# A change to a kernel

A Trainium2 kernel in raw Bass. Each change is traced through the code before it is run; then its result is given, and at the end why.

## The inputs

From the reference program:

~~~python
kernel_name = 'mk_seq_postln_d1_jaxref_r4_667b9b'
~~~

The reference program's inputs, by name, type and shape:

~~~text
L0_attn_hidden_states: float32 [4, 2048, 256]
L0_attn_Wq: float32 [256, 256]
L0_attn_Wk: float32 [256, 256]
L0_attn_Wv: float32 [256, 256]
L0_attn_Wb: float32 [4, 256]
L0_attn_conv_q: float32 [256, 4]
L0_attn_conv_k: float32 [256, 4]
L0_attn_conv_v: float32 [256, 4]
L0_attn_fir_s: float32 [4, 64, 3]
L0_attn_fir_m: float32 [4, 64, 15]
L0_attn_fir_l: float32 [4, 64, 63]
L0_attn_gate_w: float32 [4, 5, 256]
L0_attn_gate_b: float32 [4, 5]
L0_attn_log_temp: float32 [4, 1]
L0_attn_eps_param: float32 [4, 1]
L0_attn_norm_w: float32 [64]
L0_attn_Wo: float32 [256, 256]
L0_ffn_w1_w: float32 [1024, 256]
L0_ffn_w1_s: float32 [1024]
L0_ffn_w2_w: float32 [1024, 256]
L0_ffn_w2_s: float32 [1024]
L0_ffn_h1_w: float32 [1024, 1024]
L0_ffn_h1_s: float32 [1024]
L0_ffn_h2_w: float32 [1024, 1024]
L0_ffn_h2_s: float32 [1024]
L0_ffn_w3_w: float32 [256, 1024]
L0_ffn_w3_s: float32 [256]
~~~

## The kernel

This version passes the check below. Parts that the changes do not touch are left out, as marked.

~~~python
import concourse.bass as bass
from concourse import mybir
from contextlib import ExitStack
f32 = mybir.dt.float32
f32r = mybir.dt.float32r
i32 = mybir.dt.int32
ALU = mybir.AluOpType
ACT = mybir.ActivationFunctionType
AX = mybir.AxisListType
P = 128
BATCH, SEQ, D, HEADS = 4, 2048, 256, 4
DK = D // HEADS
KT = D // P
STEPS = SEQ // P
TOK = BATCH * P
CONV = 4
HALO = CONV - 1
XW = P + HALO
FIRS = (3, 15, 63)
NF = len(FIRS)
WIN = 64
FIRPAD = 3 * WIN
FCH = 4
TCH = 8
NTOE = 3
SHORT = (64 + 1 - FIRS[1]) // 16 * 16
CH = 32
NQ = P // CH
BH = BATCH * KT
NS = 2 * BH
GRP = STEPS * NS
SLOTS = GRP * NQ // P
PARTS = 4
# ... lines 34 to 42 stand in the diff
NGATE = HEADS * 5
NRAW = NGATE + HEADS + HEADS
LN_EPS = 1e-5
L2_EPS = 1e-6
C_ID, C_ATT, C_SEL, C_END = 0, P, P + P // 2, P + P // 2 + 2
HALVES = (slice(0, P // 2), slice(P // 2, P))
W1, W2, H1, H2, W3 = 0, KT * HID, 2 * KT * HID, 2 * KT * HID + HT * HID, 2 * KT * HID + 2 * HT * HID
W_END = W3 + HT * D
HC = 2 * CH
GB = BATCH // 2
GK = GB * KT
GS = 2 * GK
GROUPS = 2 * STEPS
RING = 4
WCH = W_END // GROUPS
class Stage:
    def __init__(self, nc, sems):
        self.nc, self.ctx, self.sems = nc, ExitStack(), sems
    def sb(self, name, shape, dt=f32):
        return self.ctx.enter_context(self.nc.sbuf_tensor(name, shape, dt))
    def ps(self, name, shape):
        return self.ctx.enter_context(self.nc.psum_tensor(name, shape, f32))
    def sem(self, name):
        return self.sems.enter_context(self.nc.semaphore(name))
    def pair(self, name):
        return [self.sem(f"{name}{i}") for i in range(2)]
def row(ap, t):
    names = [f"a{i}" for i in range(len(ap.shape) - 1)]
# ... lines 71 to 75 left out
def blocks_in(queue, io, keep, t):
    c = t // PART_STEPS
    if c >= 2 and t % PART_STEPS == 0:
        queue.wait_ge(keep["tri_in"][c % 2], c // 2 * 16 * NQ * PART_STEPS)
    for q in range(NQ):
        first = q // 2 * PGRP + t * NS % PGRP
        queue.dma_start(keep["tri"][first:first + NS, c * PSLOTS + q % 2, :, :],
                        io["kk_s"][q * CH:q * CH + CH, t * NS:t * NS + NS, q * CH:q * CH + CH].rearrange("i n j -> n i j")
                        ).then_inc(keep["tri_in"][c % 2], 16)
def blocks_there(engine, keep, c):
    engine.wait_ge(keep["tri_in"][c % 2], (c // 2 + 1) * 16 * NQ * PART_STEPS)
class Substitution:
    def __init__(self, engine, keep, part, outer):
        self.engine, self.slots = engine, slice(part * PSLOTS, part * PSLOTS + PSLOTS)
        self.tri, self.outer = keep["tri"][:, self.slots, :, :], outer
        self.gamT, self.neg_gamT = keep["gamT"][:, self.slots, :], keep["neg_gamT"][:, self.slots, :]
    def scaled_columns(self):
        for r in range(0, CH, 8):
            g = self.neg_gamT[:, :, 0:r + 8]
            g = bass.AP(tensor=g.tensor, offset=g.offset, ap=[g.ap[0], g.ap[1], [0, 8], g.ap[2]])
            last = self.engine.tensor_tensor(self.tri[:, :, r:r + 8, 0:r + 8], self.tri[:, :, r:r + 8, 0:r + 8], g, ALU.mult)
        return last
    def products(self, j):
        return self.outer[:, 0:PSLOTS * (CH - 1 - j) * j].rearrange("p (s i c) -> p s i c", s=PSLOTS, c=j)
    def outer_product(self, j):
        row = self.tri[:, :, j, 0:j]
        row = bass.AP(tensor=row.tensor, offset=row.offset, ap=[row.ap[0], row.ap[1], [0, CH - 1 - j], row.ap[2]])
        return self.engine.tensor_tensor(self.products(j), bcast(self.tri[:, :, j + 1:CH, j], j), row, ALU.mult)
    def update(self, j):
        below = self.tri[:, :, j + 1:CH, 0:j]
        return self.engine.tensor_tensor(below, below, self.products(j), ALU.add)
    def scaled_rows(self):
        return self.engine.tensor_tensor(self.tri, self.tri, bcast(self.gamT, CH), ALU.mult)
    def zero_above(self):
        for i in range(CH - 1):
            last = self.engine.memset(self.tri[:, :, i, i + 1:CH], 0.0)
        return last
    def ones_on_diagonal(self):
        return self.engine.memset(self.tri.rearrange("p s i j -> p s (i j)")[:, :, 0:CH * CH:CH + 1], 1.0)
def project(nc, sems, io, keep):
    st = Stage(nc, sems)
    with st.ctx:
        w_qkv = st.sb("w_qkv", [P, KT, 3 * D])
        w_gate = st.sb("w_gate", [P, KT, NGATE + HEADS])
        taps = st.sb("taps", [P, 3 * KT, CONV])
        zero = st.sb("zero", [WIN, HEADS, BATCH * DK])
        xt = [st.sb(f"xt{i}", [P, KT, BATCH, XW]) for i in range(2)]
        acc = [st.sb(f"acc{i}", [P, BATCH, P]) for i in range(3)]
        yT = [st.sb(f"yT{i}", [P, 3 * KT, TOK]) for i in range(2)]
        sq = st.sb("sq", [P, KT, TOK])
        ktok = [st.sb(f"ktok{i}", [P, BATCH, D]) for i in range(2)]
        vtok = [st.sb(f"vtok{i}", [P, HEADS, BATCH, DK]) for i in range(2)]
        sqk = st.sb("sqk", [P, BATCH, D])
        NE = PART_STEPS * BATCH
        ebeta, half0, ssk0 = (st.sb(n, [P, NE, HEADS]) for n in ("ebeta", "half0", "ssk0"))
        gam0 = st.sb("gam0", [P, 2 * PART_STEPS, 2, GK])
        lg0, mx0 = st.sb("lg0", [P, NE, HEADS, 5]), st.sb("mx0", [P, NE * HEADS])
        win0, toe, prm, itemp, eps, slope = (keep[n] for n in ("win0", "toe", "prm", "itemp", "eps", "slope"))
        NT = STEPS * BATCH
        proj = [st.ps(f"proj{i}", [P, BATCH, 2 * P]) for i in range(2)]
# ... lines 136 to 142 stand in the diff
        ident, headsel = const[:, C_ID:C_ID + P], const[:, C_SEL:C_SEL + 2]
        loaded, prm_in, itemp_done, to_exp0 = (st.sem(f"p1_{n}") for n in ("loaded", "prm_in", "itemp_done", "to_exp0"))
        zeroed = st.sem("p1_zeroed")
        zero_stored = st.sem("p1_zero_stored")
        xt_ready = st.pair("p1_xt_ready")
        proj_ready, tap_done = st.sem("p1_proj_ready"), st.sem("p1_tap_done")
        conv_step, conv_done, silu_done = st.sem("p1_conv_step"), st.sem("p1_conv_done"), st.sem("p1_silu_done")
        sq_done, sqk_done, kk_summed = st.sem("p1_sq_done"), st.sem("p1_sqk_done"), st.sem("p1_kk_summed")
        kk_stored = st.pair("p1_kk_stored")
        exp0_done, gam0_link, gam0_done, gam0_turned, gam0_out = (
            st.sem(f"p1_{n}") for n in ("exp0_done", "gam0_link", "gam0_done", "gam0_turned", "gam0_out"))
        kk_ready, ktok_ready, vtok_ready, small_ready = (st.sem(f"p1_{n}_ready") for n in ("kk", "ktok", "vtok", "small"))
        kk_out, ktok_out, vtok_out, small_out = (st.sem(f"p1_{n}_out") for n in ("kk", "ktok", "vtok", "small"))
        qk_stored, k_stored, v_stored = (st.pair(f"p1_{n}_stored") for n in ("qk", "k", "v"))
        NL = 4
        CB = 3 * KT
        with nc.Block() as block:
            @block.sync
            def _(sp):
                sp.dma_start(const[:, :], io["const"]).then_inc(loaded, 16)
                sp.dma_start(w_qkv[:, :, :], io["w_qkv"]).then_inc(loaded, 16)
                sp.dma_start(w_gate[:, :, :], io["w_gate"]).then_inc(loaded, 16)
                sp.dma_start(taps[:, :, :], io["taps"]).then_inc(loaded, 16)
                src = io["prm"]
                sp.dma_start(keep["prm"][:, :], bass.AP(tensor=src.tensor, offset=0, ap=[[0, P], [1, NGATE + 2 * HEADS]])
                             ).then_inc(prm_in, 16)
                def load(t, p):
                    sp.dma_start(xt[p][:, :, :, :], row(io["xt"], t)).then_inc(xt_ready[p], 16)
                def store(t, p, more):
# ... lines 172 to 179 left out
                    sp.wait_ge(ktok_out, n)
# ... lines 181 to 194 left out
                for first in range(0, GRP, WIN):
                    for q in range(1, NQ, 2):
                        sp.dma_start(io["f_s"][first:first + WIN, q, :, :].rearrange("n i j -> n (i j)"),
                                     zero[:, :, :].rearrange("p h d -> p (h d)")).then_inc(zero_stored, 16)
                for t in range(STEPS):
                    store(t, t % 2, t + 2 < STEPS)
                for p in range(2):
                    sp.wait_ge(qk_stored[p], 8 * STEPS)
                    sp.wait_ge(k_stored[p], 8 * STEPS + 16)
                    sp.wait_ge(v_stored[p], 64 * (STEPS // 2) + 16 * (1 - p))
                sp.wait_ge(zero_stored, 16 + 16 * (GRP // WIN) * (NQ // 2))
                sp.wait_ge(prm_in, 16)
                for p in range(2):
                    sp.wait_ge(kk_stored[p], 8 * STEPS + 16)
            @block.tensor
            def _(pe):
                pe.wait_ge(loaded, 16 * NL)
                def products(t, p, cb):
                    pe.wait_ge(conv_done, t * CB + cb + 1)
                    for half in range(2):
                        for k in range(KT):
                            last = nc.tensor.matmul(
                                proj[cb % 2][:, 2 * half:2 * half + 2, 0:XW], w_qkv[:, k, cb * P:cb * P + P],
                                xt[p][:, k, 2 * half:2 * half + 2, :], start=(k == 0), stop=(k == KT - 1))
                    last.then_inc(proj_ready, 1)
                def turn(src):
                    for b in range(BATCH):
                        for hh in range(KT):
                            last = nc.tensor.transpose(tok[:, b, hh * P:hh * P + P], src(hh, b), ident)
                    return last
                def keys(t, p):
# ... lines 226 to 239 stand in the diff
                        pe.wait_ge(kk_out, t * 4 + 2)
                    for j in range(4):
                        s = first * 2 + j
                        b, hh = s // KT, s % KT
                        for par in range(2):
                            kt = yT[p][64 * par:64 * par + DK, KT + hh, b * P:b * P + P]
                            last = nc.tensor.matmul(side[par][:, j * P:j * P + P], kt, kt, start=True, stop=True)
                            if j == 3:
                                last.then_inc(kk_ready, 1)
                def small(t, p):
                    pe.wait_ge(kk_out, t * 4 + 4)
                    for b in range(BATCH):
                        for k in range(KT):
                            for out in HALVES:
                                nc.tensor.matmul(gates[out, b, :], xt[p][:, k, b, HALO + out.start:HALO + out.stop], w_gate[:, k, :],
                                                 start=(k == 0), stop=(k == KT - 1))
                    pe.wait_ge(sq_done, t + 1)
                    for hh in range(KT):
                        for b in range(BATCH):
                            for out in HALVES:
# ... lines 260 to 268 stand in the diff
                    pe.wait_ge(xt_ready[p], n * 16 + 16)
                    for cb in range(CB):
                        products(t, p, cb)
                        if follow and cb in after:
                            after[cb](t - 1, 1 - p)
                for t in range(STEPS):
                    step(t, t % 2, t // 2, t > 0)
                for piece in after.values():
                    piece(STEPS - 1, 1)
            @block.scalar
            def _(act):
                for n in range(NTOE):
                    toeplitz(act, io, keep, n)
                act.wait_ge(prm_in, 16)
                nc.scalar.activation(itemp[:, :], prm[:, NGATE:NGATE + HEADS], ACT.Exp, scale=-1.0).then_inc(itemp_done, 1)
                act.wait_ge(loaded, 16 * NL)
                def silu(t, p, cb):
# ... lines 286 to 298 stand in the diff
                    nc.scalar.activation(ktok[p][:, :, :], tok[:, :, :], ACT.Copy).then_inc(ktok_out, 1)
                    act.wait_ge(kk_stored[p], n * 16 + 16)
                    squared_out(t, p, 0)
                def squared_out(t, p, first):
                    for g in range(first, first + 2):
                        act.wait_ge(kk_ready, t * 4 + g + 1)
                        c = g * 4
                        nc.scalar.activation(kfull[p][:, c:c + 4, :], side[g % 2][:, :].rearrange("p (s n) -> p s n", n=P),
                                             ACT.Copy).then_inc(kk_out, 1)
                def step(t, p, n, follow, fresh):
                    for cb in range(CB):
                        act.wait_ge(proj_ready, t * CB + cb + 1)
                        if cb >= 3:
                            act.wait_ge(silu_done, t * CB + cb - 2)
                        nc.scalar.activation(acc[cb % 3][:, :, :], proj[cb % 2][:, :, HALO:XW], ACT.Copy,
                                             scale=taps[:, cb, HALO:CONV]).then_inc(tap_done, 1)
                        if follow and cb == 0:
# ... lines 316 to 321 stand in the diff
                                act.wait_ge(sq_done, t - 1)
                                act.wait_ge(vtok_ready, t - 1)
                            silu(t, p, cb - 1)
                    silu(t, p, CB - 1)
                    act.wait_ge(silu_done, t * CB + CB)
                for p in range(2):
                    act.sem_inc(k_stored[p], 16)
                    act.sem_inc(kk_stored[p], 16)
                step(0, 0, 0, False, True)
                for t in range(1, STEPS):
                    step(t, t % 2, (t - 1) // 2, True, t < 2)
                    if t % PART_STEPS == 0:
                        c = t // PART_STEPS - 1
                        act.wait_ge(small_out, t + 1)
                        if c:
                            act.wait_ge(gam0_done, c)
                        nc.scalar.activation(ebeta[:, :, :], raw[:, c * NE:c * NE + NE, NGATE:NGATE + HEADS], ACT.Exp,
                                             scale=-1.0).then_inc(exp0_done, 1)
                        act.wait_ge(to_exp0, c + 1)
                        nc.scalar.activation(lg0[:, :, :, :], lg0[:, :, :, :], ACT.Exp).then_inc(exp0_done, 1)
                keys_out(STEPS - 1, 1, STEPS // 2 - 1)
                squared_out(STEPS - 1, 1, 2)
            @block.vector
            def _(dve):
                dve.wait_ge(loaded, 16 * NL)
                dve.wait_ge(prm_in, 16)
                dve.sem_inc(conv_done, 2)
                dve.sem_inc(small_out, 1)
# ... lines 350 to 353 left out
                def convolution(t, cb):
                    dve.wait_ge(tap_done, t * CB + cb + 1)
                    for j in range(HALO):
                        if j:
                            dve.wait_ge(conv_step, (t * CB + cb) * (HALO - 1) + j)
                        nc.vector.scalar_tensor_tensor(
                            out=acc[cb % 3][:, :, :], in0=proj[cb % 2][:, :, j:j + P], scalar=taps[:, cb, j:j + 1],
                            in1=acc[cb % 3][:, :, :], op0=ALU.mult, op1=ALU.add,
# ... lines 362 to 366 left out
                def values_out(t, p, n):
                    dve.wait_ge(vtok_ready, t + 1)
                    dve.wait_ge(v_stored[p], n * 64 + 16)
                    nc.vector.tensor_copy(vtok[p][:, :, :, :].rearrange("p h b d -> p b h d"),
                                          tok[:, :, :].rearrange("p b (h d) -> p b h d", d=DK)).then_inc(vtok_out, 1)
# ... lines 372 to 381 left out
                def first_logits(c):
# ... lines 383 to 386 left out
                    dve.wait_ge(small_out, (c + 1) * PART_STEPS + 1)
# ... lines 388 to 391 left out
                def first_scales(c):
                    dve.wait_ge(kk_summed, (c + 1) * PART_STEPS + 2)
                    nc.vector.tensor_scalar(ssk0[:, :, :].rearrange("p (t b) h -> p t (b h)", b=BATCH),
                                            kk[:, c * PART_STEPS:(c + 1) * PART_STEPS, :], L2_EPS, None, ALU.add)
# ... lines 396 to 399 left out
                    if c:
                        dve.wait_ge(gam0_turned, c)
                    by_matrix(nc, gam0, half0[:, :, :]).then_inc(gam0_done, 1)
                def step(t, p, n, follow):
                    for cb in range(CB):
                        convolution(t, cb)
                        if follow and cb == 2:
                            small_copies(t - 1)
                        if follow and cb == 4:
                            values_out(t - 1, 1 - p, n)
                step(0, 0, 0, False)
                for t in range(1, STEPS):
                    step(t, t % 2, (t - 1) // 2, True)
                    if t % PART_STEPS == 0:
                        first_logits(t // PART_STEPS - 1)
                        first_scales(t // PART_STEPS - 1)
                    if t % PART_STEPS == 1 and t > 1:
                        first_shares(t // PART_STEPS - 1)
                small_copies(STEPS - 1)
                values_out(STEPS - 1, 1, STEPS // 2 - 1)
            @block.gpsimd
            def _(pool):
                nc.gpsimd.memset(zero[:, :, :], 0.0).then_inc(zeroed, 1)
                nc.gpsimd.memset(win0[0:WIN, 0:BATCH, :], 0.0)
                for i in range(NTOE):
                    nc.gpsimd.memset(toe[i][0:SHORT, 0:NF - 1, :, :], 0.0).then_inc(keep["toe_zero"], 1)
                pool.sem_inc(sqk_done, 2)
                def squares(t, p):
                    pool.wait_ge(small_ready, t)
                    pool.wait_ge(silu_done, t * CB + KT)
                    nc.gpsimd.tensor_tensor(sq[:, :, :], yT[p][:, 0:KT, :], yT[p][:, 0:KT, :],
                                            ALU.mult).then_inc(sq_done, 1)
                def key_squares(t, p):
                    pool.wait_ge(ktok_out, t + 1)
                    pool.wait_ge(kk_summed, t + 2)
                    nc.gpsimd.tensor_tensor(sqk[:, :, :], ktok[p][:, :, :], ktok[p][:, :, :], ALU.mult).then_inc(sqk_done, 1)
                pool.wait_ge(loaded, 16 * NL)
                for t in range(STEPS + 1):
                    if t < STEPS:
# ... lines 439 to 448 stand in the diff
                            pool.wait_ge(keep["sub_link"], c * SUB_LINKS + 2)
                            sub.ones_on_diagonal()
# ... lines 451 to 461 stand in the diff
        pool.wait_ge(keep["sub_link"], c * SUB_LINKS + 2 * j)
        sub.outer_product(j).then_inc(keep["sub_link"], 1)
        pool.wait_ge(keep["sub_link"], c * SUB_LINKS + 2 * j + 1)
        sub.update(j).then_inc(keep["sub_link"], 1)
def early_rows(pool, sub, keep, c):
    pool.wait_ge(keep["sub_link"], (c + 1) * SUB_LINKS)
    sub.scaled_rows().then_inc(keep["inv_done"][0], 1)
def gate_logits(nc, link, keep, lg, mx, rows):
    temp = bcast(bcast_mid(keep["itemp"][:, :], rows.stop - rows.start), 5)
    link(nc.vector.tensor_tensor(lg[:, :, :, :].rearrange("p t h f -> p t (h f)"), keep["raw"][:, rows, 0:NGATE],
                                 bcast_mid(keep["prm"][:, 0:NGATE], rows.stop - rows.start), ALU.add))
    link(nc.vector.tensor_tensor(lg[:, :, :, :], lg[:, :, :, :], temp, ALU.mult))
    lgf = lg[:, :, :, :].rearrange("p t h f -> p (t h) f")
    link(nc.vector.tensor_reduce(mx[:, :], lgf, AX.X, ALU.max))
    return nc.vector.tensor_tensor(lgf, lgf, bcast(mx[:, :], 5), ALU.subtract)
def gate_shares(nc, link, keep, lg, mx, rows):
    n = rows.stop - rows.start
    lgf = lg[:, :, :, :].rearrange("p t h f -> p (t h) f")
    link(nc.vector.tensor_reduce(mx[:, :], lgf, AX.X, ALU.add))
    link(nc.vector.reciprocal(mx[:, :], mx[:, :]))
    by_head = mx[:, :].rearrange("p (t h) -> p t h", h=HEADS)
    link(nc.vector.tensor_tensor(by_head, by_head, bcast_mid(keep["slope"][:, :], n), ALU.mult))
    link(nc.vector.tensor_tensor(lgf, lgf, bcast(mx[:, :], 5), ALU.mult))
    return nc.vector.tensor_tensor(keep["pw"][:, :, :, rows].rearrange("p h f t -> p t h f"), lg[:, :, :, :],
                                   bcast(bcast_mid(keep["eps"][:, :], n), 5), ALU.add)
def toeplitz(act, io, keep, n):
    toe, toe_in = keep["toe"][n % NTOE], keep["toe_in"][n % NTOE]
    act.dma_start(toe[:, NF - 1, :, :], io["toe_long"][n]).then_inc(toe_in, 16)
    act.dma_start(toe[SHORT:, 0:NF - 1, :, :], io["toe_short"][n]).then_inc(toe_in, 16)
def by_matrix(nc, gam, half):
    for par in range(2):
        last = nc.vector.tensor_copy(gam[:, :, par, :],
                                     half.rearrange("p (v b) (k r) -> p v r (b k)", v=2 * PART_STEPS, r=2)[:, :, par, :])
    return last
def turn_scales(nc, out, gam, ident):
    for rows in HALVES:
        last = nc.tensor.matmul(out[rows, :], gam[rows, :, :, :].rearrange("p t r s -> p (t r s)"), ident[rows, rows],
                                start=True, stop=True)
    return last
def weights_fir(nc, sems, io, keep):
    st = Stage(nc, sems)
    with st.ctx:
        half = st.sb("half", [P, PART_STEPS * BATCH, HEADS])
        lg = st.sb("lg", [P, PART_STEPS * BATCH, HEADS, 5])
        mx = st.sb("mx", [P, PART_STEPS * BATCH * HEADS])
        beta = st.sb("beta", [P, PART_STEPS * BATCH, HEADS])
        ssk = st.sb("ssk", [P, STEPS * BATCH, HEADS])
        rq = st.sb("rq", [P, STEPS * BATCH, HEADS])
        gam = st.sb("gam", [P, 2 * PART_STEPS, 2, GK])
# ... lines 511 to 522 left out
        ident = const[:, C_ID:C_ID + P]
# ... lines 524 to 528 left out
        gam_ps = gam_bank[:, 0:PGRP]
# ... lines 530 to 534 left out
        LAST = slice((PARTS - 1) * PART_STEPS * BATCH, STEPS * BATCH)
        def inverses_there(engine, c):
            if c < PARTS - 1:
                engine.wait_ge(keep["inv_done"][0], c + 1)
            else:
                engine.wait_ge(keep["inv_done"][1], 1)
        exps, roots = st.sem("p2_exps"), st.sem("p2_roots")
        chain, to_exp, to_root, pw_done = st.sem("p2_chain"), st.sem("p2_to_exp"), st.sem("p2_to_root"), st.sem("p2_pw_done")
        gam_done, gam_turned, upper_zero = st.sem("p2_gam_done"), st.sem("p2_gam_turned"), st.sem("p2_upper_zero")
        inv_stored, turned = st.sem("p2_inv_stored"), st.sem("p2_turned")
        turned_stored = st.pair("p2_turned_stored")
        tables_turned, tables_out = st.sem("p2_tables_turned"), st.sem("p2_tables_out")
        win_in = st.pair("p2_win_in")
        conv_ready, weighed, two_done = st.sem("p2_conv_ready"), st.sem("p2_weighed"), st.sem("p2_two_done")
        mixed_done, mixed_stored = st.sem("p2_mixed_done"), st.pair("p2_mixed_stored")
        columns_scaled, above_zero = st.sem("p2_columns_scaled"), st.sem("p2_above_zero")
        with nc.Block() as block:
            @block.sync
            def _(sp):
                def windows(h, i):
                    e, t = i // BATCH, i % BATCH * (STEPS // BATCH)
                    steps = slice(t, t + STEPS // BATCH)
                    after = slice(t + 1, t + 1 + STEPS // BATCH)
                    parts = [(slice(0, P), slice(0, P), after)] if e else [
                        (slice(0, WIN), slice(WIN, P), steps), (slice(WIN, P), slice(0, WIN), after)]
                    for rows, tokens, ts in parts:
                        sp.dma_start(win[h % 2][rows, e * NT + t * BATCH:e * NT + steps.stop * BATCH, :],
                                     io["v_s"][h, tokens, ts, :, :].rearrange("p t b d -> p (t b) d")).then_inc(win_in[h % 2], 16)
                def store(h):
                    sp.wait_ge(mixed_done, (h + 1) * NG)
# ... lines 565 to 572 stand in the diff
                    if h + 1 < HEADS and g < BATCH:
                        windows(h + 1, 2 * g)
                        windows(h + 1, 2 * g + 1)
                    if h and g == 2:
                        store(h - 1)
                    if n in D_OUT:
                        c = D_OUT[n]
                        inverses_there(sp, c)
                        blocks_out("g_s", 0, tri[:, c * PSLOTS, :, :], c, inv_stored)
                    if n in T_OUT:
                        c = T_OUT[n]
                        sp.wait_ge(turned, c + 1)
# ... lines 585 to 593 stand in the diff
                def convolve(n):
                    h, g, part = n // NG, n % NG, n // PER_TOE
                    if g == 0 and h:
                        pe.wait_ge(win_in[h % 2], (h + 1) // 2 * (16 * NWIN))
                    if n % PER_TOE == 0:
                        pe.wait_ge(toe_in[part % NTOE], part // NTOE * 32 + 32)
                    if n >= 2:
                        pe.wait_ge(weighed, n - 1)
                    for c in range(FCH):
                        last = nc.tensor.matmul(conv[n % 2][:, c // 2, c % 2 * NF * WIN:(c % 2 + 1) * NF * WIN],
                                                win[h % 2][:, :, g * FCH + c], toe[part % NTOE][:, :, n % PER_TOE * FCH + c, :],
                                                start=True, stop=True)
                    last.then_inc(conv_ready, 1)
                pe.wait_ge(keep["toe_zero"], NTOE)
                convolve(0)
                convolve(1)
                pe.wait_ge(gam_done, 1)
                turn_scales(nc, gam_ps, gam, ident).then_inc(gam_turned, 1)
                pe.wait_ge(pw_done, 1)
                for h in range(HEADS):
                    for f in range(NF):
                        for e in range(2):
                            part = slice(e * WIN, e * WIN + WIN)
                            c = (h * NF + f) * WIN
                            last = nc.tensor.matmul(pw_ps[part, c:c + WIN], pw[part, h, f, :], ident[part, part],
                                                    start=True, stop=True)
                last.then_inc(tables_turned, 1)
                for n in range(2, NGRP):
                    convolve(n)
            @block.scalar
            def _(act):
# ... lines 625 to 631 stand in the diff
                nc.scalar.activation(beta[:, :, :], raw[:, LAST, NGATE:NGATE + HEADS], ACT.Exp, scale=-1.0).then_inc(exps, 1)
                act.wait_ge(to_exp, 1)
                nc.scalar.activation(lg[:, :, :, :], lg[:, :, :, :], ACT.Exp).then_inc(exps, 1)
                act.wait_ge(tables_turned, 1)
                act.wait_ge(to_root, 1)
                nc.scalar.activation(pwT[:, :, :].rearrange("p h (f m) -> p (h f) m", m=WIN)[:, :, ::-1],
                                     pw_ps.rearrange("p (n m) -> p n m", m=WIN), ACT.Copy).then_inc(tables_out, 1)
                act.wait_ge(gam_turned, 1)
                for scale, dst in ((-1.0, keep["neg_gamT"]), (1.0, keep["gamT"])):
                    nc.scalar.activation(dst[:, SLOTS - PSLOTS:SLOTS, :], gam_ps.rearrange("p (q i) -> p q i", i=CH),
                                         ACT.Copy, scale=scale).then_inc(tables_out, 1)
                nc.scalar.activation(scales[:, 0, :, :].rearrange("p t (b h) -> p (t b) h", b=BATCH), ssk[:, :, :], ACT.Sqrt)
                nc.scalar.activation(rq[:, :, :], rq[:, :, :], ACT.Sqrt).then_inc(roots, 1)
                for n in range(HEADS * DK // TCH - NTOE):
                    act.wait_ge(conv_ready, (n + 1) * PER_TOE)
                    toeplitz(act, io, keep, n + NTOE)
                    if n in TURNS:
                        turn(TURNS[n])
            @block.vector
            def _(dve):
                links = [0]
                def link(ins):
                    links[0] += 1
                    ins.then_inc(chain, 1)
                    dve.wait_ge(chain, links[0])
                gate_logits(nc, link, keep, lg, mx, LAST).then_inc(to_exp, 1)
                link(nc.vector.tensor_scalar(ssk[:, :, :].rearrange("p (t b) h -> p t (b h)", b=BATCH), kk[:, :, :],
                                             L2_EPS, None, ALU.add))
# ... lines 660 to 685 left out
                sub = Substitution(nc.vector, keep, PARTS - 1, outer)
                for n in range(NGRP):
                    weigh(n)
                    if n == 1:
                        blocks_there(dve, keep, PARTS - 1)
                        dve.wait_ge(tables_out, 3)
                        dve.wait_ge(above_zero, 1)
                        sub.scaled_columns().then_inc(columns_scaled, 1)
# ... lines 694 to 696 left out
                    if 4 <= n < SUB_END:
                        for i in range(((n - 4) * 5 + 3) // 4, ((n - 4) * 5 + 8) // 4):
                            link(sub.update(i // 2 + 1) if i % 2 else sub.outer_product(i // 2 + 1))
                    if n == SUB_END:
                        dve.wait_ge(upper_zero, 1)
                        sub.scaled_rows().then_inc(keep["inv_done"][1], 1)
            @block.gpsimd
            def _(pool):
                late = Substitution(nc.gpsimd, keep, PARTS - 1, None)
                blocks_there(pool, keep, PARTS - 1)
                late.zero_above().then_inc(above_zero, 1)
                sub = Substitution(nc.gpsimd, keep, PARTS - 2, keep["outer0"])
                early_columns(pool, sub, keep, PARTS - 2, EARLY_END, CH - 1)
                early_rows(pool, sub, keep, PARTS - 2)
# ... lines 711 to 722 left out
def delta(nc, sems, io, keep):
    st = Stage(nc, sems)
    with st.ctx:
# ... lines 726 to 745 left out
        S = st.sb("S", [P, 2, GK, 2, DK])
# ... lines 747 to 770 left out
        ident = const[:, C_ID:C_ID + P]
# ... lines 772 to 794 left out
        with nc.Block() as block:
            @block.sync
            def _(sp):
                def group_in(v, r, n):
# ... lines 799 to 809 left out
                    for half, name in enumerate(("f_s", "g_s")):
                        sp.dma_start(tt[r][:, :, half * CH:half * CH + CH], io[name][mats].rearrange("s q i j -> (q i) s j")).then_inc(prep_in[p], 16)
                def slots_in(part, t):
                    rows, u = slice(part * HC, part * HC + HC), 2 * t + part
                    for first, end in ((0, GB), (GB, BATCH)) if u % RING == RING - 1 else ((0, BATCH),):
                        r = (u + first // GB) % RING
                        places = slice(r, r + (end - first) // GB)
                        sp.dma_start(vtok[rows, :, places, :, :].rearrange("p h r b d -> p h (r b d)"),
                                     io["v_s"][:, rows, t + 1, first:end, :].rearrange("h p b d -> p h (b d)")).then_inc(slots[part][t % 2], 16)
                        sp.dma_start(mix[rows, places, :, :, :].rearrange("p r b h d -> p (r b h) d"),
                                     io["mix_s"][part, t, first:end, :, :, :].rearrange("b h m d -> m (b h) d")).then_inc(slots[part][t % 2], 16)
# ... lines 821 to 865 left out
            def _(pe):
# ... lines 867 to 890 left out
                def first_round(v, r):
                    pe.wait_ge(a_out, v)
                    for c in range(GS):
                        for rows in HALVES:
# ... lines 895 to 897 left out
                def second_round(v, r):
                    pe.wait_ge(n_out, v + 1)
                    for c in range(GS):
                        for rows in HALVES:
# ... lines 902 to 940 left out
                def turn(u, r):
                    pe.wait_ge(on_done, u + 1)
                    pe.wait_ge(res_done, u + 2)
                    for k in range(GK):
                        last = nc.tensor.transpose(turned[:, k, :], o[r % 2][:, k, :, :].rearrange("p r d -> p (r d)"), ident)
# ... lines 946 to 984 left out
            def _(act):
# ... lines 986 to 1033 left out
                for n in range(3):
                    for rows, first in ((slice(0, HC), 0), (slice(HC, P), 1)):
                        if n < 2:
                            last = nc.scalar.activation(tables[rows, n, first:first + GROUPS, :], sources[n][rows, :, :], ACT.Copy)
                        else:
                            for b in range(GB):
                                last = nc.scalar.activation(
                                    tables[rows, n, first:first + GROUPS, b * HEADS:b * HEADS + HEADS],
# ... lines 1042 to 1211 left out
def ffn(nc, sems, io, keep):
    outer = Stage(nc, sems)
    with outer.ctx:
# ... lines 1215 to 1227 left out
        ident = keep["const"][:, C_ID:C_ID + P]
# ... lines 1229 to 1256 left out
        with nc.Block() as block:
            @block.sync
            def _(sp):
                sp.dma_start(scol[:, :], io["scol"]).then_inc(par_in, 16)
                src = io["srow"]
                sp.dma_start(srow[:, :], bass.AP(tensor=src.tensor, offset=0, ap=[[0, P], [1, D]])).then_inc(par_in, 16)
# ... lines 1263 to 1267 left out
                def stream(t):
                    w = io["ffn_w"]
                    for n in range(WBLOCKS):
                        sp.wait_ge(blk_used, t * WBLOCKS + n + 1)
                        if n < HT:
                            for j, base in enumerate((W1, W2)):
# ... lines 1274 to 1300 left out
            def _(pe):
                def turn(p, n):
                    pe.wait_ge(x_in[p], n * 16 + 16)
                    for k in range(KT):
                        for b in range(BATCH):
                            last = nc.tensor.transpose(T[:, k, b * P:b * P + P], x1[p][:, b, k * P:k * P + P], ident)
                    last.then_inc(tr_ready, 1)
                def layers(t, general):
# ... lines 1309 to 1318 left out
                    for layer in range(3):
                        kts = HT if layer else KT
                        for m in range(HT):
# ... lines 1322 to 1324 left out
                            for j in range(1 if layer else 2):
# ... lines 1326 to 1333 left out
                                for k in range(kts):
# ... lines 1335 to 1339 left out
                                    for i, part in enumerate(parts):
# ... lines 1341 to 1345 left out
                def last_layer(t, general):
# ... lines 1347 to 1358 left out
                    else:
                        for first in range(2):
                            for k in range(HT):
                                if first == 0:
                                    pe.wait_ge(lo_done, t * BLOCKS + 2 * HT + k + 1)
                                for i in range(2):
                                    for b in (first, first + 2):
# ... lines 1366 to 1522 left out
def build(nc, io):
    sems = ExitStack()
    with sems:
        whole = Stage(nc, sems)
        with whole.ctx:
# ... lines 1528 to 1532 left out
            early = Stage(nc, sems)
            with early.ctx:
                keep["raw"] = early.sb("raw", [P, STEPS * BATCH, NRAW])
                keep["prm"] = early.sb("prm", [P, NGATE + 2 * HEADS])
                keep["kk"] = early.sb("kk", [P, STEPS, BATCH * HEADS])
                keep["tri"] = early.sb("tri", [P, SLOTS, CH, CH])
                keep["tri_in"], keep["inv_done"] = early.pair("tri_in"), early.pair("inv_done")
                keep["gamT"], keep["neg_gamT"] = early.sb("gamT", [P, SLOTS, CH]), early.sb("neg_gamT", [P, SLOTS, CH])
                keep["outer0"] = early.sb("outer0", [P, PSLOTS * (CH // 2) * (CH // 2)])
                keep["sub_link"] = early.sem("sub_link")
                keep["itemp"], keep["eps"], keep["slope"] = (early.sb(n, [P, HEADS]) for n in ("itemp", "eps", "slope"))
                keep["win0"] = early.sb("win0", [P, 2 * STEPS * BATCH, DK])
                keep["toe"] = [early.sb(f"toe{i}", [P, NF, TCH, WIN]) for i in range(NTOE)]
                keep["toe_in"], keep["toe_zero"] = [early.sem(f"toe_in{i}") for i in range(NTOE)], early.sem("toe_zero")
# ... lines 1547 to 1554 left out
def host_layout(np, a):
# ... lines 1556 to 1568 left out
    for f, (n, k) in enumerate(zip(("fir_s", "fir_m", "fir_l"), FIRS)):
# ... lines 1570 to 1583 left out
SCRATCH = {
# ... lines 1585 to 1588 left out
    "f_s": (GRP, NQ, CH, CH),
    "g_s": (GRP, NQ, CH, CH),
# ... lines 1591 to 1594 left out
def kernel(**inputs):
# ... lines 1596 to 1600 left out
    io = {k[3:]: nc.dram_tensor(k, v.shape, f32, kind="ExternalInput").ap() for k, v in arrays.items()}
    for k, shape in SCRATCH.items():
        io[k] = nc.dram_tensor(k, shape, f32).ap()
    io["out"] = nc.dram_tensor("out", (BATCH, SEQ, D), f32, kind="ExternalOutput").ap()
# ... lines 1605 to 1607 left out
~~~

## The check

Each version is built for the chip and then run in the instruction-level simulator with its race detector on. The run must end, and the outputs must be finite and agree with the reference within bounds. A version can fail by a data race, a semaphore race, a deadlock, NaN or inf, wrong values, a read of memory that it has not written, or a refusal by the build. The simulator fills memory that was never written with NaN and refuses most reads of bytes that still belong to an earlier tile.

## Change 1, to the kernel above

~~~diff
--- before.py
+++ after.py
@@ -34,9 +34,9 @@
 PART_STEPS = STEPS // PARTS
 PSLOTS = SLOTS // PARTS
 PGRP = GRP // PARTS
-EARLY_COLS = {6: (0, 1, 8), 7: (0, 8, 14), 8: (0, 14, 20), 9: (0, 20, 31),
-              10: (1, 1, 8), 11: (1, 8, 14), 12: (1, 14, 20), 13: (1, 20, 31),
-              14: (2, 1, 8), 15: (2, 8, 15), 16: (2, 15, 25)}
+EARLY_COLS = {6: ((0, 1, 8),), 7: ((0, 8, 14),), 8: ((0, 14, 20),), 9: ((0, 20, 28),),
+              10: ((0, 28, 31), (1, 1, 6)), 11: ((1, 6, 12),), 12: ((1, 12, 18),), 13: ((1, 18, 24),),
+              14: ((1, 24, 31), (2, 1, 4)), 15: ((2, 4, 10),), 16: ((2, 10, 25),)}
 EARLY_END = 25
 HID = 1024
 HT = HID // P
@@ -136,7 +136,7 @@
         side = [st.ps(f"side{i}", [P, 512]) for i in range(2)]
         tok = st.ps("tok", [P, BATCH, D])
         gates = side[0][:, 0:BATCH * 24].rearrange("p (b n) -> p b n", b=BATCH)
-        gam_ps = side[0][:, P:P + PGRP]
+        gam_ps = tok[:, 0, 0:PGRP]
         norms = side[1][:, 0:BATCH * HEADS].rearrange("p (b n) -> p b n", b=BATCH)
         kfull = [st.sb(f"kfull{i}", [P, NS, P]) for i in range(2)]
         const, raw, kk = keep["const"], keep["raw"], keep["kk"]
@@ -226,14 +226,7 @@
                     pe.wait_ge(silu_done, t * CB + 2 * KT)
                     pe.wait_ge(vtok_out, t + 1)
                     pe.wait_ge(small_out, t + 1)
-                    c = t // PART_STEPS - 1
-                    early = c in range(PARTS - 1) and t % PART_STEPS == 1
-                    if early:
-                        pe.wait_ge(gam0_done, c + 1)
-                        turn_scales(nc, gam_ps, gam0, ident).then_inc(gam0_turned, 1)
                     turn(lambda hh, b: yT[p][:, KT + hh, b * P:b * P + P]).then_inc(ktok_ready, 1)
-                    if early:
-                        pe.wait_ge(gam0_out, 2 * c + 2)
                     squared(t, p, 0)
                 def squared(t, p, first):
                     if first:
@@ -260,9 +253,17 @@
                                 last = nc.tensor.matmul(norms[out, b, 2 * hh:2 * hh + 2], sq[:, hh, b * P + out.start:b * P + out.stop],
                                                         headsel, start=True, stop=True)
                     last.then_inc(small_ready, 1)
+                    c = t // PART_STEPS - 1
+                    if c in range(PARTS - 1) and t % PART_STEPS == 0:
+                        pe.wait_ge(ktok_out, t + 1)
+                        pe.wait_ge(gam0_done, c + 1)
+                        turn_scales(nc, gam_ps, gam0, ident).then_inc(gam0_turned, 1)
                 def values(t, p):
                     pe.wait_ge(silu_done, t * CB + CB)
                     pe.wait_ge(ktok_out, t + 1)
+                    c = t // PART_STEPS - 1
+                    if c in range(PARTS - 1) and t % PART_STEPS == 0:
+                        pe.wait_ge(gam0_out, 2 * c + 2)
                     turn(lambda hh, b: yT[p][:, 2 * KT + hh, b * P:b * P + P]).then_inc(vtok_ready, 1)
                 after = {0: keys, 1: lambda t, p: squared(t, p, 2), 2: small, 4: values}
                 def step(t, p, n, follow):
@@ -286,13 +287,14 @@
                     act.wait_ge(conv_done, t * CB + cb + 3)
                     nc.scalar.activation(yT[p][:, cb, :].rearrange("p (b n) -> p b n", b=BATCH),
                                          acc[cb % 3][:, :, :], ACT.Silu).then_inc(silu_done, 1)
-                def keys_out(t, p, n):
+                def scales_out(t):
                     c = t // PART_STEPS - 1
-                    if c in range(PARTS - 1) and t % PART_STEPS == 1:
+                    if c in range(PARTS - 1) and t % PART_STEPS == 0:
                         act.wait_ge(gam0_turned, c + 1)
                         for scale, dst in ((-1.0, keep["neg_gamT"]), (1.0, keep["gamT"])):
                             nc.scalar.activation(dst[:, c * PSLOTS:c * PSLOTS + PSLOTS, :], gam_ps.rearrange("p (q i) -> p q i", i=CH),
                                                  ACT.Copy, scale=scale).then_inc(gam0_out, 1)
+                def keys_out(t, p, n):
                     act.wait_ge(ktok_ready, t + 1)
                     act.wait_ge(k_stored[p], n * 16 + 16)
                     act.wait_ge(sqk_done, t + 1)
@@ -316,6 +318,8 @@
                             keys_out(t - 1, 1 - p, n)
                         if follow and cb == 1:
                             squared_out(t - 1, 1 - p, 2)
+                        if follow and cb == 3:
+                            scales_out(t - 1)
                         if cb >= 1:
                             if cb == 1 and not fresh:
                                 act.wait_ge(qk_stored[p], (n + 1 - p) * 16)
@@ -439,10 +443,11 @@
                         squares(t, t % 2)
                     if t:
                         key_squares(t - 1, 1 - t % 2)
-                    if t in EARLY_COLS:
-                        c, first, end = EARLY_COLS[t]
+                    for c, first, end in EARLY_COLS.get(t, ()):
                         sub = Substitution(nc.gpsimd, keep, c, keep["outer0"])
                         if first == 1:
+                            blocks_there(pool, keep, c)
+                            sub.zero_above().then_inc(keep["sub_link"], 1)
                             pool.wait_ge(gam0_out, 2 * c + 2)
                             pool.wait_ge(keep["sub_link"], c * SUB_LINKS + 1)
                             sub.scaled_columns().then_inc(keep["sub_link"], 1)
@@ -451,11 +456,6 @@
                         early_columns(pool, sub, keep, c, first, end)
                         if end == CH - 1:
                             early_rows(pool, sub, keep, c)
-                    if t % PART_STEPS == 1 and t > 1:
-                        c = t // PART_STEPS - 1
-                        if c < PARTS - 1:
-                            blocks_there(pool, keep, c)
-                            Substitution(nc.gpsimd, keep, c, None).zero_above().then_inc(keep["sub_link"], 1)
 SUB_LINKS = 2 + 2 * (CH - 2)
 def early_columns(pool, sub, keep, c, first, end):
     for j in range(first, end):
@@ -565,8 +565,9 @@
                     sp.dma_start(io["mix_s"][:, :, :, h, :, :].rearrange("e t b m d -> (e t b) m d"),
                                  mixed[h % 2][:, :, :]).then_inc(mixed_stored[h % 2], 16)
                 def blocks_out(name, odd, src, c, stored):
-                    sp.dma_start(io[name][c * PGRP:c * PGRP + PGRP, odd:NQ:2, :, :].rearrange("n q i j -> q n (i j)"),
-                                 src.rearrange("p i j -> p (i j)")).then_inc(stored, 16)
+                    for chunk, rows in enumerate(HALVES):
+                        sp.dma_start(io[name][c * PGRP:c * PGRP + PGRP, 2 * chunk + odd, :, :].rearrange("n i j -> n (i j)"),
+                                     src[rows, :, :].rearrange("p i j -> p (i j)")).then_inc(stored, 16)
                 for n in range(HEADS * DK // TCH):
                     h, g = n // (DK // TCH), n % (DK // TCH)
                     sp.wait_ge(conv_ready, (n + 1) * PER_TOE)
@@ -585,9 +586,9 @@
                         blocks_out("g_s", 1, turned_inv[c % 2][:, 1, :, :], c, turned_stored[c % 2])
                         blocks_out("f_s", 0, turned_inv[c % 2][:, 0, :, :], c, turned_stored[c % 2])
                 store(HEADS - 1)
-                sp.wait_ge(inv_stored, 16 * PARTS)
+                sp.wait_ge(inv_stored, 32 * PARTS)
                 for u in range(2):
-                    sp.wait_ge(turned_stored[u], 32 * (PARTS // 2))
+                    sp.wait_ge(turned_stored[u], 64 * (PARTS // 2))
                     sp.wait_ge(mixed_stored[u], 16 * (HEADS // 2))
             @block.tensor
             def _(pe):
@@ -625,7 +626,7 @@
                 def turn(c):
                     inverses_there(act, c)
                     if c >= 2:
-                        act.wait_ge(turned_stored[c % 2], 32 * (c // 2))
+                        act.wait_ge(turned_stored[c % 2], 64 * (c // 2))
                     nc.scalar.activation(turned_inv[c % 2][:, :, :, :],
                                          tri[:, c * PSLOTS:c * PSLOTS + PSLOTS, :, :].rearrange("p q i c -> p q c i"),
                                          ACT.Copy).then_inc(turned, 1)
~~~

### Trace

1. Hunks in order.
- `EARLY_COLS` becomes tuples of (c, first, end), with new column splits.
- `gam_ps` moves from `side[0]` to `tok[:, 0, 0:PGRP]`.
- PE `keys` loses `turn_scales` and the `gam0_out` wait. `small` gains the turn and `values` gains the wait, at t%4==0.
- ACT: the scale copies become `scales_out(t - 1)`, called at cb 3.
- Pool: loops over pieces, and `blocks_there` and `zero_above` move inside `first == 1`.
- `blocks_out`: one DMA becomes two, over `HALVES`, and the totals on `inv_stored` and `turned_stored` double.

2. Sizes: PART_STEPS=4, PSLOTS=2, PGRP=64, NS=16, GRP=256, CB=6. `tok` is [128,4,256] fp32, 4 KiB, two banks. `proj` takes four banks and `side` two, so all eight are in use. `gam_ps` is [128,64] in `tok`'s first bank. The rearrange "(q i)" with i=32 gives q=2, equal to the destination's PSLOTS. Each `turn_scales` matmul has K=64, M=64, N=64 and writes partitions 0:64 or 64:128, with `start=True, stop=True`. Operands are legal: PE writes PSUM and ACT reads it.

3. Is `tok` free when the scales land? In step 5 (t-1=4), PE runs keys(4) at cb 0, squared at cb 1 and small(4) at cb 2. The key transposes in `tok` are read by ACT's `ktok` copy, which increments `ktok_out`. The new `pe.wait_ge(ktok_out, t + 1)` stands before `turn_scales`. The older value data was read by DVE before keys(4), under `pe.wait_ge(vtok_out, t + 1)`. The bank has no reader left at that point.

4. Do the value transposes overwrite the scales too soon? values(4) waits `gam0_out` >= 2c+2 = 2, which is both ACT copies for c=0. For c=1 the wait is 4, for c=2 it is 6, each matching two increments per part. Between turn and values PE writes only `proj`. DVE's `values_out(4)` waits `vtok_ready` 5, later still. No two engines meet in that bank. Accumulation bits do not matter: every scale matmul has `start=True` and the transposes here do not accumulate.

5. Does removing the wait from `keys` expose `side[0]`? Its other contents are `gates`, whose reader is covered by `pe.wait_ge(small_out, t + 1)`, still there, and the key products of `squared`, whose ACT reader is covered by `pe.wait_ge(kk_out, t * 4 + 4)` in the `small` before. The scales no longer sit there.

6. Can PE block in small(4)? `small_ready` is incremented before the new waits, so DVE's small copies proceed. `ktok_out` 5 comes from ACT at step 5 cb 0, which needs keys(4), already issued. `gam0_done` 1 comes from DVE's `by_matrix`. The printed text puts that after the body of `first_scales`, but lines 396 to 399 are left out and could hold a `def first_shares`. This matters: `first_scales(0)` is called after DVE step 4, `first_shares(0)` after DVE step 5. In the second case DVE step 5 would need products(5, 3), which follow small(4), and a cycle would close.

7. Which body is it? `first_scales` prints `ssk0 = kk + L2_EPS`. `by_matrix` consumes `half0` and fills `gam0`. The shares belong to `gate_shares`, which writes `keep["pw"]` and never touches `gam0`. Four hidden lines suit an `exp0_done` wait plus the `half0` arithmetic. The printed lines favour `first_scales`, but do not prove it. Under that reading DVE sends `gam0_done` before step 5 begins. Its inputs are `kk_summed` 6, from values_out(3) in step 4, and the ACT exponentials issued after ACT step 4. Neither depends on small(4). This remains the open risk.

8. ACT at step 5 cb 3: the tap copy needs products(5, 3), which PE issues after `turn_scales`. ACT then waits `gam0_turned` 1, already due. PE goes on to products(5, 4), which waits `conv_done` 30+4+1=35. The initial 2 plus 33 convolutions, through cb 2, reach that. Convolution cb 2 needs only ACT's tap at cb 2, earlier in ACT order. values(4) then waits for `gam0_out`, which ACT issues without needing values(4). For c=1 (step 9) and c=2 (step 13) the same order holds. DVE's wait on `gam0_turned` c before reusing `gam0` meets a turn made four steps earlier.

9. Column pieces. c=0: 1-8, 8-14, 14-20, 20-28, 28-31. c=1: 1-6, 6-12, 12-18, 18-24, 24-31. c=2: 1-4, 4-10, 10-25, and the later block runs `EARLY_END`=25 to 31. No gap and no repeat. Pool's loop reaches t=16.

10. `sub_link`: SUB_LINKS=62. c=0: zero gives 1, scaled columns 2, each j adds two, and j=30 ends at 62. `early_rows` waits 62. In iteration 10 the piece (0,28,31) ends and rows are scaled, then (1,1,6) begins: zero gives 63, the wait is 62+1=63, columns 64, and j=1 waits 62+2=64. At t=14, c=2 starts from 124: zero gives 125, wait 125, columns 126. `outer0` is reused only after c=1's last update, since `early_rows` waited for it. `scaled_columns` is held behind `zero_above` by the explicit wait, so overlapping diagonal blocks are ordered.

11. Are blocks loaded? `blocks_there` for c=0 now runs at t=6 and waits `tri_in[0]` 256. Part 2's loads on that semaphore wait for 256 first, so its increments cannot fill the count. c=1 waits 256 on `tri_in[1]`; c=2 waits 512 on `tri_in[0]`. All three come later than before. `gam0_out` 2, 4, 6 arrive in ACT steps 5, 9, 13, ahead of Pool iterations 6, 10, 14, whose own squares produce nothing those ACT steps require.

12. `blocks_out`: formerly q-major over `odd:4:2`, so partition 64*k+n goes to q=odd+2k. Now chunk k sends rows 64k..64k+63 to q=2*chunk+odd, the same bytes. `src` is 3-D in all three calls, and both sides are [64,1024]. f_s with odd=0 fills q 0 and 2; the zeros fill 1 and 3. `inv_stored`: 4 parts × 2 DMAs × 16 = 128 = 32*PARTS. `turned_stored[u]`: 2 parts × 4 DMAs × 16 = 128 = 64*2. Before overwriting for c=2 or 3, ACT waits 64, all four stores of part c-2. Those waits require the full total.

13. Weighing: the riskiest new access is the scale matmul into `tok`, closed by `pe.wait_ge(ktok_out, t + 1)` before it and `pe.wait_ge(gam0_out, 2 * c + 2)` after it. Every counted semaphore balances. The only path to failure is a deadlock if `gam0_done` is raised in `first_shares`, which the names and data flow speak against. The forecast is a pass.

Verdict before the run: it passes the check (chance of passing: 82 in 100).

### Result

The version passed the check. It also gave the right result on a Trainium2 chip.

## Why change 1 passed

A near version failed with a data race:

~~~text
PsumBankConflict: PSUM bank conflict (core 0): DVE READ(side1) and the earlier PE WRITE(side1) both use PSUM bank 5, partitions 0-31, and nothing orders them: the earlier instruction is PE instruction #445 and engine DVE is only synchronized with PE instructions through #444.
Prior Instruction I-889 :  PE Matmult wait:S[p1_gam0_done]>=1 out=[dt.float32@side1_set+128:[[512, 64], [1, 64]]] in=[dt.float32@const_set:[[194, 64], [1, 64]], dt.float32@gam0_set:[[64, 64], [1, 64]]] start_tensor_calc=True stop_tensor_calc=True tile_size=(64, 64) tile_position=(0, 0) 
[cut]
~~~

From that version to this one (the hunks that bear on the fault; 3 others are left out):

~~~diff
--- before.py
+++ after.py
@@ -137,5 +137,5 @@
         tok = st.ps("tok", [P, BATCH, D])
         gates = side[0][:, 0:BATCH * 24].rearrange("p (b n) -> p b n", b=BATCH)
-        gam_ps = side[1][:, P:P + PGRP]
+        gam_ps = tok[:, 0, 0:PGRP]
         norms = side[1][:, 0:BATCH * HEADS].rearrange("p (b n) -> p b n", b=BATCH)
         kfull = [st.sb(f"kfull{i}", [P, NS, P]) for i in range(2)]
@@ -259,4 +256,5 @@
                     c = t // PART_STEPS - 1
                     if c in range(PARTS - 1) and t % PART_STEPS == 0:
+                        pe.wait_ge(ktok_out, t + 1)
                         pe.wait_ge(gam0_done, c + 1)
                         turn_scales(nc, gam_ps, gam0, ident).then_inc(gam0_turned, 1)
@@ -264,4 +262,7 @@
                     pe.wait_ge(silu_done, t * CB + CB)
                     pe.wait_ge(ktok_out, t + 1)
+                    c = t // PART_STEPS - 1
+                    if c in range(PARTS - 1) and t % PART_STEPS == 0:
+                        pe.wait_ge(gam0_out, 2 * c + 2)
                     turn(lambda hh, b: yT[p][:, 2 * KT + hh, b * P:b * P + P]).then_inc(vtok_ready, 1)
                 after = {0: keys, 1: lambda t, p: squared(t, p, 2), 2: small, 4: values}
~~~

The easiest place to break is the PSUM bank that receives the scale matmul. In the near version `gam_ps = side[1][:, P:P + PGRP]` shared `side[1]` with `norms`. The message names a PE matmul with `p1_gam0_done`, writing `side1_set+128`, as #445, against a DVE read of side1 synchronized only through #444. The cut text hides the DVE instruction; it is likely the copy of `norms`. That copy is released by `last.then_inc(small_ready, 1)`, raised just before `turn_scales`, so it runs beside the scale matmul. Disjoint columns do not help: by the message and the Trainium skill's PSUM page, the unit is bank and 32-partition quadrant.

Here `gam_ps = tok[:, 0, 0:PGRP]` lies in a bank that the small copies do not read. The readers of `tok` are closed on both sides. ACT's key copy is finished by `pe.wait_ge(ktok_out, t + 1)` before the turn, and DVE's value copy by `pe.wait_ge(vtok_out, t + 1)` in `keys`. ACT's two scale copies are finished by `pe.wait_ge(gam0_out, 2 * c + 2)` before the value transposes. What this version would do without those waits is not run.

The trace in hindsight. The forecast was right. Steps 3 and 4 decided it, with both waits around the scales in `tok`. Step 5 covered only `side[0]`; the trace did not compare `side[1]`, where the near version failed. Step 8 is false in "a turn made four steps earlier": under the trace's own `first_scales` reading, DVE waits for `gam0_turned` 1 after its step 8, and the turn stands in PE step 5, three steps earlier. The order still holds. Steps 6 and 7 rested on left-out lines 396 to 399. The pass settles that doubt: with `by_matrix` in a function called after DVE step 5, DVE would need `products(5, 3)`, which PE issues after the `gam0_done` wait, and the run would hang.

To carry over. When a PSUM view moves or its matmul is issued earlier, list every reader of the whole bank, neighbours in other columns included, and find the wait that puts each one before the write and the wait that guards the next overwrite.
